# A change to a kernel

A Trainium2 kernel in raw Bass. Each change is traced through the code before it is run; then its result is given, and at the end why.

## The inputs

The reference program's inputs, by name, type and shape:

~~~text
x: float32 [6250, 256]
src: int32 [100000]
dst: int32 [100000]
edge_type_64: int32 [100000]
L0_gnn_query_emb: float32 [256]
L0_gnn_Wq: float32 [256, 256]
L0_gnn_bq: float32 [256]
L0_gnn_Wk: float32 [256, 256]
L0_gnn_bk: float32 [256]
L0_gnn_Wv: float32 [256, 256]
L0_gnn_bv: float32 [256]
L0_gnn_rel_w: float32 [64, 64]
L0_gnn_Wo: float32 [256, 256]
L0_gnn_bo: float32 [256]
L0_gnn_gamma: float32 [256]
L0_gnn_beta: float32 [256]
L0_mix_Wqkv: float32 [1536, 256]
L0_mix_Wout: float32 [256, 512]
L0_mix_bout: float32 [256]
L0_ffn_W1: float32 [256, 1024]
L0_ffn_b1: float32 [1024]
L0_ffn_Wg: float32 [1024, 8]
L0_ffn_bg: float32 [8]
L0_ffn_Wd: float32 [8, 1024, 256]
L0_ffn_bd: float32 [8, 256]
~~~

## The kernel

This version passes the check below. Parts that the changes do not touch are left out, as marked.

~~~python
import itertools
from contextlib import ExitStack
import numpy as np
import concourse.bass as bass
from concourse import mybir
F32 = mybir.dt.float32
BF16 = mybir.dt.bfloat16
I32 = mybir.dt.int32
ALU = mybir.AluOpType
ACT = mybir.ActivationFunctionType
AX_X = mybir.AxisListType.X
P = 128
C = 256
KC = C // P
N = 6250
E = 100000
QUAD = 4
NBLK = 52
NPAD = NBLK * P
XBLK = NBLK + 2
RBLK = 49
PBLK = 50
H, D = 4, 64
NREL = 64
MH, MD = 8, 64
MI = MH * MD
HID = 1024
HC = HID // P
NEXP = 8
EPS = 1e-5
WCAT = 3 * C + 2 * MI
TS_ROWS = 104
TS_COLS = 8
# ... lines 34 to 37 left out
    def __init__(self, eng, sem, base=0):
        self.eng, self.sem, self.base, self.n = eng, sem, base, 0
# ... lines 40 to 44 left out
def rows(ap, k):
    return ap.rearrange("(k p) f -> p k f", k=k)
def stage_weights(nc, A, M, R):
    with ExitStack() as ctx:
        sb = lambda name, shape, dt=F32: ctx.enter_context(nc.sbuf_tensor(name, shape, dt))
        sem = lambda name: ctx.enter_context(nc.semaphore(name))
# ... lines 51 to 64 left out
        wcat, bias = M["wcat"], M["bias"]
# ... lines 66 to 149 left out
def stage_project(nc, A, M, R):
    with ExitStack() as ctx:
        sb = lambda name, shape, dt=F32: ctx.enter_context(nc.sbuf_tensor(name, shape, dt))
        ps = lambda name, shape: ctx.enter_context(nc.psum_tensor(name, shape, F32))
        sem = lambda name: ctx.enter_context(nc.semaphore(name))
# ... lines 155 to 158 left out
        mv = sb("pmv", [P, 2])
# ... lines 160 to 176 left out
        t_ps = ps("pt_ps", [P, KC, P])
# ... lines 178 to 189 left out
        S = {n: sem("p_" + n) for n in names.split()}
        wcat, bias, q3 = M["wcat"], M["bias"], M["q3"]
# ... lines 192 to 195 left out
        TURNS = PBLK // 2
# ... lines 197 to 352 left out
            def turn(w, n):
                pe.wait_ge(S["xn_ready"], n + 1)
                pe.wait_ge(S["xnt_ready"], n)
                for k in range(KC):
                    ins = nc.tensor.transpose(t_ps[:, k, :], xn[:, w, k * P:(k + 1) * P], M["ident"][:])
                ins.then_inc(S["turned"], 1)
# ... lines 359 to 366 left out
                ins = nc.tensor.transpose(t_ps[:, k, :], xn[:, 0, k * P:(k + 1) * P], M["ident"][:])
# ... lines 368 to 385 left out
        sb = lambda name, shape, dt=F32: ctx.enter_context(nc.sbuf_tensor(name, shape, dt))
        sem = lambda name: ctx.enter_context(nc.semaphore(name))
# ... lines 388 to 413 left out
        S = {n: sem("t_" + n) for n in names.split()}
# ... lines 415 to 503 left out
SLOTS = 16
HALF = SLOTS // 2
GROUPS = 4
GROUP = SLOTS // GROUPS
TURNS_E = T // SLOTS
def stage_scores(nc, A, M, R):
    with ExitStack() as ctx:
        sb = lambda name, shape, dt=F32: ctx.enter_context(nc.sbuf_tensor(name, shape, dt))
        sem = lambda name: ctx.enter_context(nc.semaphore(name))
        kv = sb("s_kv", [P, SLOTS, 2 * C])
        index = sb("s_index", [P, GROUPS, GROUP], I32)
        local = sb("s_local", [P, 2, HALF * P], BF16)
        kind = sb("s_kind", [P, 2, GROUP * P], BF16)
# ... lines 517 to 519 left out
        part = sb("s_part", [P, 2, HALF, H])
        q_ps = [ctx.enter_context(nc.psum_tensor(f"s_q_ps{b}", [P, GROUP, C], F32)) for b in range(2)]
        rel_ps = [ctx.enter_context(nc.psum_tensor(f"s_rel_ps{b}", [P, 2 * GROUP, D], F32)) for b in range(2)]
        gathered = [sem(f"s_gathered{g}") for g in range(GROUPS)]
# ... lines 524 to 526 left out
        S = {n: sem("s_" + n) for n in names.split()}
# ... lines 528 to 580 left out
        def _(pool):
            with pool.Fori(0, TURNS_E) as i:
                for g in range(GROUPS):
# ... lines 584 to 588 left out
                    for b in range(GROUP):
                        last = g == GROUPS - 1
                        nc.gpsimd.indirect_dma_start(out=kv[:, g * GROUP + b, 0:C if last else 2 * C], out_offset=None,
                                                     in_=R["kv"].rearrange("n (a c) -> (n a) c", a=2) if last else R["kv"],
                                                     in_offset=bass.IndirectOffsetOnAxis(ap=index[:, g, b:b + 1], axis=0)
# ... lines 594 to 631 left out
        def _(pe):
            at_block = [pe.alloc_register(f"s_at{u}") for u in range(SLOTS)]
            with pe.Fori(0, TURNS_E) as i:
                regs = load_row(pe, at_block, M["blk"][0:1, bass.ds(i * SLOTS, SLOTS)], RBLK - 1)
                for g in range(GROUPS):
# ... lines 637 to 641 left out
                    for u in range(GROUP):
# ... lines 643 to 647 left out
                        half = slice(b * NREL, (b + 1) * NREL)
# ... lines 649 to 652 left out
def stage_softmax(nc, A, M, R):
    with ExitStack() as ctx:
        sb = lambda name, shape, dt=F32: ctx.enter_context(nc.sbuf_tensor(name, shape, dt))
        sem = lambda name: ctx.enter_context(nc.semaphore(name))
# ... lines 657 to 672 left out
        bank = [ctx.enter_context(nc.psum_tensor(f"m_bank{b}", [P, 4, P], F32)) for b in range(4)]
# ... lines 674 to 681 left out
        S = {n: sem("m_" + n) for n in names.split()}
# ... lines 683 to 719 left out
                ins = nc.tensor.transpose(small[0:H, j, 0:TS_ROWS], ends[:, j, :], M["ident"][0:TS_ROWS, 0:TS_ROWS])
# ... lines 721 to 723 left out
                ins = nc.tensor.transpose(small[0:TS_ROWS, j, 0:H], carry[:, j, :], M["ident"][0:H, 0:H])
# ... lines 725 to 808 left out
AGG = C + H
def stage_aggregate(nc, A, M, R):
    with ExitStack() as ctx:
        sb = lambda name, shape, dt=F32: ctx.enter_context(nc.sbuf_tensor(name, shape, dt))
        sem = lambda name: ctx.enter_context(nc.semaphore(name))
# ... lines 814 to 817 left out
        index = sb("a_index", [P, GROUP], I32)
# ... lines 819 to 824 left out
        S = {n: sem("a_" + n) for n in names.split()}
        POOL_TILES = (range(0, GROUP), range(GROUP, HALF))
        ACT_TILES = (range(GROUP, HALF), range(0, GROUP))
        sums = M["sums"]
# ... lines 829 to 842 left out
        def _(act):
# ... lines 844 to 848 left out
            with act.Fori(0, TURNS_E) as i:
                for h in range(2):
# ... lines 851 to 854 left out
                    nc.scalar.copy(ex[:, h].rearrange("p u h -> p (u h)"),
                                   M["scores"][:, bass.ds(hh, 1), :].rearrange("p a c -> p (a c)")).then_inc(S["ex_ready"], 1)
# ... lines 857 to 869 left out
        def _(pool):
            nc.gpsimd.memset(sums[:], 0.0).then_inc(S["zeroed"], 1)
            pool.wait_ge(S["started"], 1)
            def gather(turn):
                pool.wait_ge(S["index_ready"], turn + 1)
                pool.nop(nofuse=True)
                for b in range(GROUP):
                    nc.gpsimd.indirect_dma_start(out=v[:, 1, GROUP + b, :], out_offset=None,
                                                 in_=R["kv"].rearrange("n (a c) -> (n a) c", a=2),
                                                 in_offset=bass.IndirectOffsetOnAxis(ap=index[:, b:b + 1], axis=0)
                                                 ).then_inc(tail_in, 16)
# ... lines 881 to 902 left out
        def _(dve):
# ... lines 904 to 915 left out
            def add(h, i, regs):
                for u in range(HALF):
# ... lines 918 to 922 left out
                    at = (sums, odd)[u % 2][:, bass.ds(regs[h * HALF + u], 1), :].rearrange("p a c -> p (a c)")
                    nc.vector.tensor_tensor(at, at, sum_ps[u][:], ALU.add).then_inc(S["added"], 1)
# ... lines 925 to 929 left out
            with dve.Fori(0, TURNS_E - 1) as i:
                prepare(1, i * 2 + 1)
                regs = row(i)
# ... lines 933 to 936 left out
            regs = row(i)
# ... lines 938 to 957 left out
def load_row(eng, regs, row, most):
    eng.load(regs, row)
# ... lines 960 to 965 stand in the diff
        ps = lambda name, shape: ctx.enter_context(nc.psum_tensor(name, shape, F32))
        sem = lambda name: ctx.enter_context(nc.semaphore(name))
        wo = sb("n_wo", [P, KC, C])
        bo = sb("n_bo", [P, C])
# ... lines 970 to 977 stand in the diff
        xnt = sb("n_xnt", [P, 2, QUAD, KC * P])
# ... lines 979 to 986 stand in the diff
        rstd = sb("n_rstd", [P, 2, QUAD])
        wg = sb("h_wg", [P, HC, LANES])
        bg = sb("h_bg", [P, NEXP])
        fold = sb("h_fold", [P, NEXP])
        ht = sb("h_ht", [P, HC, QUAD * P])
        lt = sb("h_lt", [P, QUAD * P])
        swap_ps = [ps(f"n_swap_ps{b}", [P, 2, KC * P]) for b in range(2)]
        y_ps = ps("n_y_ps", [P, QUAD, C])
        h_ps = [ps(f"h_h_ps{b}", [P, QUAD * P]) for b in range(2)]
        l_ps = ps("h_l_ps", [P, QUAD * P])
        z_ps = ps("h_z_ps", [P, QUAD, NEXP])
        fixed_in = sem("n_fixed_in")
# ... lines 999 to 1028 stand in the diff
                sp.dma_start(xn[:, w, 0:n], quad(R["xn"], q)).then_inc(rest_in[w], 16)
                sp.dma_start(x[:, w, 0:n], quad(A["x"], q)).then_inc(rest_in[w], 16)
            load_v(0)
            sp.dma_start(wo[:], rows(A["L0_gnn_Wo"], KC)).then_inc(fixed_in, 16)
# ... lines 1033 to 1040 stand in the diff
            sp.wait_ge(S["padded"], 1)
# ... lines 1042 to 1057 stand in the diff
            nc.gpsimd.tensor_tensor(beta[:], beta[:], bout[:], ALU.add).then_inc(S["bias_ready"], 1)
            pool.wait_ge(S["bias_ready"], 1)
# ... lines 1060 to 1080 left out
            for s in range(NQ + 1):
                if s < NQ:
                    prepare_rest(s)
                if s + 1 < NQ:
                    prepare_v(s + 1)
                if s >= 1:
# ... lines 1087 to 1098 stand in the diff
                    act.wait_ge(S["h_done"], q * HC + c + 1)
                    if q >= 1 and c == 0:
# ... lines 1101 to 1107 stand in the diff
                act.wait_ge(S[f"mv{j}_ready"], q * QUAD + n)
# ... lines 1109 to 1122 stand in the diff
                    deviation(s - 2, 1)
# ... lines 1124 to 1136 stand in the diff
            graph = Steps(dve, S["g_steps"])
            second = Steps(dve, S["s_steps"])
# ... lines 1139 to 1142 left out
            nc.vector.tensor_reduce(fold[:], M["ident"][:].rearrange("p (j e) -> p e j", e=LANES)[:, 0:NEXP, :], AX_X,
                                    ALU.add).then_inc(S["folded"], 1)
            nc.vector.memset(M["logits"][:, RBLK:, :], 0.0).then_inc(S["rest_set"], 1)
# ... lines 1146 to 1150 left out
            def statistics(st, src, j, n):
                for b in range(n):
                    st.mark(nc.vector.bn_stats(stats[:, j, b, :], src[:, b, :]))
                st.settle()
                for b in range(n):
                    nc.vector.bn_aggr(mv[:, j, b, :], stats[:, j, b, :]).then_inc(S[f"mv{j}_ready"], 1)
# ... lines 1157 to 1160 left out
            def messages(q):
                w, n = q % 2, full(q)
                at = sums[:, q * QUAD:q * QUAD + n, 0:C]
                part = at.rearrange("p b (h d) -> p b h d", d=D)
# ... lines 1165 to 1168 left out
                nc.vector.tensor_tensor(v[:, w, 0:n], v[:, w, 0:n], at, ALU.add).then_inc(S["msg_ready"], 1)
            def graph_moments(q):
                w, n = q % 2, full(q)
                dve.wait_ge(S["y_done"], q + 1)
                dve.wait_ge(S["xn_ready"], q + 1)
                nc.vector.tensor_tensor(y[:, w, 0:n], y_ps[:, 0:n], xn[:, w, 0:n], ALU.add).then_inc(S["y_sum"], 1)
                dve.wait_ge(S["y_sum"], q + 1)
                statistics(graph, y[:, w], 0, n)
            def graph_norm(q):
                w, n = q % 2, full(q)
                inverse(graph, 0, q, n)
                for b in range(n):
                    ins = nc.vector.tensor_scalar(y[:, w, b, :], y[:, w, b, :], mv[:, 0, b, 0:1], rstd[:, 0, b:b + 1],
                                                  ALU.subtract, ALU.mult)
                ins.then_inc(S["y_normed"], 1)
# ... lines 1184 to 1201 stand in the diff
                n = full(q) * P
                dve.wait_ge(S["high_done"], q + 1)
                nc.vector.tensor_copy(lt[:, 0:n], l_ps[:, 0:n]).then_inc(S["l_copied"], 1)
            def read_logits(q):
                n = full(q)
                dve.wait_ge(S["l_done"], q + 1)
                nc.vector.tensor_tensor(M["logits"][:, q * QUAD:q * QUAD + n, :], z_ps[:, 0:n, :],
                                        bg[:, None, :].broadcast_to([P, n, NEXP]), ALU.add).then_inc(S["z_read"], 1)
# ... lines 1210 to 1224 left out
            dve.wait_ge(S["z_read"], NQ)
            dve.wait_ge(S["rest_set"], 1)
        @block.tensor
        def _(pe):
            pe.wait_ge(fixed_in, 80)
            def swap_bank(n):
# ... lines 1231 to 1239 stand in the diff
                                                      src[:, b, k * P:(k + 1) * P], M["ident"][:])
# ... lines 1241 to 1249 stand in the diff
                    for k in range(KC):
                        ins = nc.tensor.matmul(y_ps[:, b, :], turned[:, b, k * P:(k + 1) * P], wo[:, k, :],
                                               start=(k == 0), stop=(k == KC - 1))
                ins.then_inc(S["y_done"], 1)
# ... lines 1254 to 1260 stand in the diff
                                                   M["z"][:, k, :], start=(k == 0), stop=(k == KC - 1))
# ... lines 1262 to 1278 stand in the diff
                    pe.wait_ge(S["l_copied"], q)
                n = full(q) * P
                for j in range(HALF_C):
                    c = half * HALF_C + j
                    ins = nc.tensor.matmul(l_ps[j * LANES:(j + 1) * LANES, 0:n], wg[:, c, :], ht[:, c, 0:n],
                                           start=(half == 0), stop=(half == 1), skip_group_check=True)
                ins.then_inc(S[done], 1)
# ... lines 1286 to 1292 left out
            pe.wait_ge(S["gate_in"], 64)
            pe.wait_ge(S["folded"], 1)
            for s in range(NQ + 4):
                run = 0 <= s - 3 < NQ
                if s < NQ:
                    turn_messages(s)
# ... lines 1299 to 1320 stand in the diff
        sb = lambda name, shape, dt=F32: ctx.enter_context(nc.sbuf_tensor(name, shape, dt))
        sem = lambda name: ctx.enter_context(nc.semaphore(name))
        largest = sb("r_largest", [P, NBLK])
        prob = sb("r_prob", [P, NBLK, NEXP])
# ... lines 1325 to 1331 left out
        before = sb("r_before", [P, NEXP, NBLK])
# ... lines 1333 to 1349 left out
        expert = sb("r_expert", [P, NTILE])
# ... lines 1351 to 1355 left out
        CHUNK = 7
        chunks = range(0, RBLK, CHUNK)
        S = {n: sem("r_" + n) for n in names.split()}
        block = ctx.enter_context(nc.Block())
        @block.sync
        def _(sp):
            for e in range(NEXP):
                sp.dma_start(M["wd"][:, e], rows(A["L0_ffn_Wd"][e], HC)).then_inc(S["experts_in"], 16)
            sp.dma_start(M["bd"][:].rearrange("p e n -> p (e n)"), A["L0_ffn_bd"].rearrange("(a e) n -> a (e n)", a=1)
                         .broadcast_to([P, NEXP * C])).then_inc(S["experts_in"], 16)
            sp.wait_ge(S["experts_in"], 16 * (1 + NEXP))
# ... lines 1367 to 1388 left out
        def _(dve):
# ... lines 1390 to 1394 left out
            then(nc.vector.tensor_reduce(largest[:], M["logits"][:], AX_X, ALU.max))
            nc.vector.tensor_tensor(prob[:], M["logits"][:], by_node(largest), ALU.subtract).then_inc(S["shifted"], 1)
# ... lines 1397 to 1439 left out
            for lo in chunks:
                part = slice(lo, lo + CHUNK)
# ... lines 1442 to 1447 left out
            dve.wait_ge(S["tiles_hot"], len(chunks))
# ... lines 1449 to 1452 left out
            nc.vector.tensor_scalar(M["expert"][:], expert[0:1, :], -1.0, None, ALU.add).then_inc(S["expert_ready"], 1)
            st.mark(nc.vector.memset(M["near"][:], 0))
            dve.wait_ge(S["placed"], 1)
            st.mark(nc.vector.tensor_copy(M["weight"][:], perm_ps[:, 1, :]))
# ... lines 1457 to 1460 left out
            st.mark(nc.vector.tensor_copy(M["token"][:], id_f[:]))
            then(nc.vector.tensor_scalar(M["near"][:, 0:NTILE // QUAD, :].rearrange("p t b -> p (t b)"), id_f[:],
                                         float(N - 1), None, ALU.min))
            dve.wait_ge(S["expert_ready"], 1)
        @block.tensor
        def _(pe):
# ... lines 1467 to 1471 left out
            for c, lo in enumerate(chunks):
                pe.wait_ge(S["lanes_hot"], c + 1)
                pe.wait_ge(S["weighted"], c + 1)
                for b in range(lo, lo + CHUNK):
                    ins = nc.tensor.matmul(perm_ps[:].rearrange("p k t -> p (k t)"), lane_hot[:, b, :],
                                           placed_value[:, b].rearrange("p k t -> p (k t)"),
                                           start=(b == 0), stop=(b == RBLK - 1))
            ins.then_inc(S["placed"], 1)
def stage_experts(nc, A, M, R, out):
    with ExitStack() as ctx:
# ... lines 1482 to 1502 stand in the diff
                for s in (*gathered, *scattered, *S.values()):
                    pool.sem_clear(s)
# ... lines 1505 to 1627 stand in the diff
             "lane64": sb("lane64", [P, 1]), "col": sb("col", [P, P]),
             "bound": sb("bound", [P, NBLK]), "count": sb("count", [EROWS, NBLK]),
# ... lines 1630 to 1636 stand in the diff
            M["src"] = sbe("src", [P, TS_ROWS + 2, TS_COLS])
            M["local"] = sbe("local", [P, TS_ROWS, TS_COLS])
            M["segment"] = sbe("segment", [TS_ROWS, TS_COLS * P])
            M["scores"] = sbe("scores", [P, TS_ROWS, TS_COLS * H])
            with ExitStack() as queries:
                M["q3"] = queries.enter_context(nc.sbuf_tensor("q3", [P, NBLK, 3, C], BF16))
                with ExitStack() as project:
# ... lines 1644 to 1646 left out
                    stage_weights(nc, A, M, R)
                    stage_project(nc, A, M, R)
                stage_tiles(nc, A, M, R)
# ... lines 1650 to 1656 stand in the diff
                dbg(nc, M, R)
# ... lines 1658 to 1668 left out
def kernel(**inputs):
# ... lines 1670 to 1675 left out
    src, kind = arrays.pop("src"), arrays.pop("edge_type_64")
# ... lines 1677 to 1684 left out
    ins = {name: nc.dram_tensor(f"in_{name}", a.shape, mybir.dt.from_np(a.dtype), kind="ExternalInput").ap()
           for name, a in arrays.items()}
# ... lines 1687 to 1690 left out
~~~

## The check

Each version is built for the chip and then run in the instruction-level simulator with its race detector on. The run must end, and the outputs must be finite and agree with the reference within bounds. A version can fail by a data race, a semaphore race, a deadlock, NaN or inf, wrong values, a read of memory that it has not written, or a refusal by the build. The simulator fills memory that was never written with NaN and refuses most reads of bytes that still belong to an earlier tile.

## Change 1, to the kernel above

~~~diff
--- before.py
+++ after.py
@@ -960,6 +960,7 @@
     return [eng.snap(r, min_val=0, max_val=most) for r in regs]
 NQ = NBLK // QUAD
 LANES = 32
+HALF_C = HC // 2
 def stage_nodes(nc, A, M, R):
     with ExitStack() as ctx:
         sb = lambda name, shape, dt=F32: ctx.enter_context(nc.sbuf_tensor(name, shape, dt))
@@ -970,8 +971,8 @@
         gamma = sb("n_gamma", [P, C])
         beta = sb("n_beta", [P, C])
         bout = sb("n_bout", [P, C])
-        rden = sb("n_rden", [P, NBLK, H])
-        none = sb("n_none", [P, NBLK])
+        rden = sb("n_rden", [P, RBLK, H])
+        none = sb("n_none", [P, RBLK])
         v = sb("n_v", [P, 2, QUAD, C])
         x = sb("n_x", [P, 2, QUAD, C])
         xn = sb("n_xn", [P, 2, QUAD, C])
@@ -979,8 +980,12 @@
         y = sb("n_y", [P, 2, QUAD, C])
         z = sb("n_z", [P, 2, QUAD, C])
         turned = sb("n_turned", [P, QUAD, KC * P])
-        out = sb("n_out", [P, 2, QUAD, 2 * C])
+        x1 = sb("n_x1", [P, 2, QUAD, C])
+        x2 = sb("n_x2", [P, QUAD, C])
         x2t = sb("n_x2t", [P, 2, QUAD, KC * P])
+        hid = sb("h_hid", [P, 2, QUAD, HALF_C * P])
+        w1 = sb("h_w1", [P, KC, HID])
+        b1 = sb("h_b1", [P, HC])
         stats = sb("n_stats", [P, 2, QUAD, 6])
         mv = sb("n_mv", [P, 2, QUAD, 2])
         std = sb("n_std", [P, 2, QUAD])
@@ -999,30 +1004,37 @@
         v_in = [sem(f"n_v_in{w}") for w in range(2)]
         rest_in = [sem(f"n_rest_in{w}") for w in range(2)]
         stored = [sem(f"n_stored{w}") for w in range(2)]
+        hid_out = [sem(f"h_hid_out{w}") for w in range(2)]
         names = ("den_steps bias_ready v_ready xn_ready x_ready scaled msg_ready y_done y_sum y_normed y_scaled "
                  "x1_ready x2_ready mv0_ready mv1_ready std0_ready std1_ready g_steps s_steps swap_done swap_copied h_done gelu_done low_done "
                  "high_done l_copied l_done z_read padded gate_in folded rest_set")
         S = {n: sem("n_" + n) for n in names.split()}
         sums = M["sums"]
-        HALF_C = HC // 2
         full = lambda q: min(QUAD, RBLK - q * QUAD)
         halves = lambda q: [range(lo, min(lo + 2, full(q))) for lo in range(0, full(q), 2)]
-        swaps = list(itertools.accumulate([0] + [len(halves(s - d)) for s in range(NQ + 2) for d in range(3)
-                                                 if 0 <= s - d < NQ]))
-        kinds = [(s - d, d) for s in range(NQ + 2) for d in range(3) if 0 <= s - d < NQ]
-        swap_no = lambda q, d: swaps[kinds.index((q, d))]
+        uses = []
+        for step in range(NQ + 4):
+            here = lambda lag: 0 <= step - lag < NQ
+            uses += [("messages", step, m) for m in range(len(halves(step)))] if here(0) else []
+            uses += [("tokens", step - 4, c) for c in range(6, HC)] if here(4) else []
+            uses += [("mixer", step - 1, m) for m in range(len(halves(step - 1)))] if here(1) else []
+            uses += [("tokens", step - 3, c) for c in range(HALF_C)] if here(3) else []
+            uses += [("x2", step - 2, m) for m in range(len(halves(step - 2)))] if here(2) else []
+            uses += [("tokens", step - 3, c) for c in range(HALF_C, 6)] if here(3) else []
+        use_no = {use: n for n, use in enumerate(uses)}
+        after = lambda kind, q: use_no[kind, q, (HC if kind == "tokens" else len(halves(q))) - 1] + 1
         block = ctx.enter_context(nc.Block())
         quad = lambda ap, q: ap[q * QUAD * P:(q * QUAD + full(q)) * P, :].rearrange("(b p) c -> p b c", p=P)
         @block.sync
         def _(sp):
             def load_v(q):
                 if q >= 2:
-                    sp.wait_ge(S["swap_done"], swap_no(q - 2, 0) + len(halves(q - 2)))
+                    sp.wait_ge(S["swap_done"], after("messages", q - 2))
                 sp.dma_start(v[:, q % 2, 0:full(q)], quad(R["kv"][:, C:], q)).then_inc(v_in[q % 2], 16)
             def load_rest(q):
                 w, n = q % 2, full(q)
                 if q >= 2:
-                    sp.wait_ge(S["swap_done"], swap_no(q - 2, 1) + len(halves(q - 2)))
+                    sp.wait_ge(S["swap_done"], after("mixer", q - 2))
                     sp.wait_ge(S["y_scaled"], 2 * (q - 1))
                 sp.dma_start(xnt[:, w, 0:n], R["xnt"][q * QUAD:q * QUAD + n].rearrange("b p n -> p b n")
                              ).then_inc(rest_in[w], 16)
@@ -1033,8 +1045,8 @@
             for tile, name in ((bo, "L0_gnn_bo"), (gamma, "L0_gnn_gamma"), (beta, "L0_gnn_beta"), (bout, "L0_mix_bout")):
                 sp.dma_start(tile[:], A[name].rearrange("(a n) -> a n", a=1).broadcast_to([P, C])).then_inc(fixed_in, 16)
             load_rest(0)
-            sp.dma_start(M["w1"][:], rows(A["L0_ffn_W1"], KC)).then_inc(S["gate_in"], 16)
-            sp.dma_start(M["b1"][:], A["L0_ffn_b1"].rearrange("(c p) -> p c", p=P),
+            sp.dma_start(w1[:], rows(A["L0_ffn_W1"], KC)).then_inc(S["gate_in"], 16)
+            sp.dma_start(b1[:], A["L0_ffn_b1"].rearrange("(c p) -> p c", p=P),
                          allow_slow_non_contiguous=True).then_inc(S["gate_in"], 16)
             sp.dma_start(bg[:], A["L0_ffn_bg"].rearrange("(a n) -> a n", a=1).broadcast_to([P, NEXP])
                          ).then_inc(S["gate_in"], 16)
@@ -1042,16 +1054,25 @@
             sp.dma_start(wg[:, :, 0:NEXP], rows(A["L0_ffn_Wg"], HC)).then_inc(S["gate_in"], 16)
             load_v(1)
             load_rest(1)
-            for s in range(1, NQ + 2):
+            def store_hidden(q, half):
+                sp.wait_ge(S["swap_copied"], use_no["tokens", q, half * HALF_C + HALF_C - 1] + 1)
+                lo = C + half * HALF_C * P
+                sp.dma_start(quad(R["xh"][:, lo:lo + HALF_C * P], q), hid[:, half, 0:full(q)]).then_inc(hid_out[half], 16)
+            for s in range(1, NQ + 4):
                 if s + 1 < NQ:
                     load_v(s + 1)
                     load_rest(s + 1)
-                if s >= 2:
+                if s >= 4:
+                    store_hidden(s - 4, 1)
+                if 0 <= s - 2 < NQ:
                     q = s - 2
-                    sp.wait_ge(S["x2_ready"], q + 1)
-                    sp.dma_start(quad(R["x12"], q), out[:, q % 2, 0:full(q)]).then_inc(stored[q % 2], 16)
+                    sp.wait_ge(S["x1_ready"], q + 1)
+                    sp.dma_start(quad(R["xh"][:, 0:C], q), x1[:, q % 2, 0:full(q)]).then_inc(stored[q % 2], 16)
+                if 0 <= s - 3 < NQ:
+                    store_hidden(s - 3, 0)
             for w in range(2):
                 sp.wait_ge(stored[w], 16 * ((NQ + 1 - w) // 2))
+                sp.wait_ge(hid_out[w], 16 * NQ)
         @block.gpsimd
         def _(pool):
             pool.wait_ge(fixed_in, 80)
@@ -1087,12 +1108,21 @@
                     scale(s - 1)
         @block.scalar
         def _(act):
-            def swap_copy(q, d, to):
-                for k, part in enumerate(halves(q)):
-                    n = swap_no(q, d) + k
+            def swap_copy(kind, q, to):
+                for m, part in enumerate(halves(q)):
+                    n = use_no[kind, q, m]
                     act.wait_ge(S["swap_done"], n + 1)
                     nc.scalar.copy(to[:, part.start:part.stop, :], swap_ps[n % 2][:, 0:len(part), :]
                                    ).then_inc(S["swap_copied"], 1)
+            def tokens_copy(q, c):
+                n, half = use_no["tokens", q, c], c // HALF_C
+                at = c % HALF_C * P
+                if q >= 1:
+                    act.wait_ge(hid_out[half], 16 * q)
+                act.wait_ge(S["swap_done"], n + 1)
+                nc.scalar.copy(hid[:, half, 0:full(q), at:at + P],
+                               swap_ps[n % 2][:].rearrange("p a (u n) -> p (a u) n", n=P)[:, 0:full(q), :]
+                               ).then_inc(S["swap_copied"], 1)
             def gelu(q, chunks):
                 n = full(q) * P
                 for c in chunks:
@@ -1101,7 +1131,9 @@
                         act.wait_ge(S["low_done"], q)
                     if q >= 1 and c == HALF_C:
                         act.wait_ge(S["high_done"], q)
-                    nc.scalar.activation(ht[:, c, 0:n], h_ps[c % 2][:, 0:n], ACT.Gelu, bias=M["b1"][:, c:c + 1]
+                    if q >= 1:
+                        act.wait_ge(S["swap_done"], use_no["tokens", q - 1, c] + 1)
+                    nc.scalar.activation(ht[:, c, 0:n], h_ps[c % 2][:, 0:n], ACT.Gelu, bias=b1[:, c:c + 1]
                                          ).then_inc(S["gelu_done"], 1)
             def deviation(q, j):
                 n = full(q)
@@ -1109,14 +1141,17 @@
                 nc.scalar.activation(std[:, j, 0:n], mv[:, j, 0:n, 1], ACT.Sqrt, bias=M["eps"][:]
                                      ).then_inc(S[f"std{j}_ready"], 1)
             act.wait_ge(S["gate_in"], 64)
-            for s in range(NQ + 3):
-                run = 0 <= s - 3
+            for s in range(NQ + 4):
+                run = 0 <= s - 3 < NQ
                 if s < NQ:
                     if s >= 1:
                         act.wait_ge(S["y_done"], s)
-                    swap_copy(s, 0, turned)
-                if run:
-                    gelu(s - 3, range(0, 2))
+                    swap_copy("messages", s, turned)
+                for c in range(2):
+                    if run:
+                        gelu(s - 3, range(c, c + 1))
+                    if s >= 4:
+                        tokens_copy(s - 4, 6 + c)
                 if 0 <= s - 1 < NQ:
                     deviation(s - 1, 0)
                 if 0 <= s - 2 < NQ:
@@ -1124,13 +1159,17 @@
                 if 0 <= s - 1 < NQ:
                     if s >= 3:
                         act.wait_ge(S["x1_ready"], s - 2)
-                    swap_copy(s - 1, 1, z[:, (s - 1) % 2])
+                    swap_copy("mixer", s - 1, z[:, (s - 1) % 2])
                 if run:
-                    gelu(s - 3, range(2, 6))
+                    for c in range(2, 6):
+                        gelu(s - 3, range(c, c + 1))
+                        tokens_copy(s - 3, c - 2)
                 if 0 <= s - 2 < NQ:
-                    swap_copy(s - 2, 2, x2t[:, s % 2])
+                    swap_copy("x2", s - 2, x2t[:, s % 2])
                 if run:
-                    gelu(s - 3, range(6, HC))
+                    for c in range(6, HC):
+                        gelu(s - 3, range(c, c + 1))
+                        tokens_copy(s - 3, c - 2)
         @block.vector
         def _(dve):
             st = Steps(dve, S["den_steps"])
@@ -1184,18 +1223,19 @@
             def second_moments(q):
                 w, n = q % 2, full(q)
                 dve.wait_ge(S["y_scaled"], q * 2 + 2)
-                dve.wait_ge(S["swap_copied"], swap_no(q, 1) + len(halves(q)))
+                dve.wait_ge(S["swap_copied"], after("mixer", q))
                 if q >= 2:
                     dve.wait_ge(stored[w], q // 2 * 16)
-                    dve.wait_ge(S["swap_done"], swap_no(q - 2, 2) + len(halves(q - 2)))
-                nc.vector.tensor_tensor(out[:, w, 0:n, 0:C], z[:, w, 0:n], y[:, w, 0:n], ALU.add).then_inc(S["x1_ready"], 1)
+                nc.vector.tensor_tensor(x1[:, w, 0:n], z[:, w, 0:n], y[:, w, 0:n], ALU.add).then_inc(S["x1_ready"], 1)
                 dve.wait_ge(S["x1_ready"], q + 1)
-                statistics(second, out[:, w, :, 0:C], 1, n)
+                statistics(second, x1[:, w], 1, n)
             def second_norm(q):
                 w, n = q % 2, full(q)
                 inverse(second, 1, q, n)
+                if q >= 1:
+                    dve.wait_ge(S["swap_done"], after("x2", q - 1))
                 for b in range(n):
-                    ins = nc.vector.tensor_scalar(out[:, w, b, C:], out[:, w, b, 0:C], mv[:, 1, b, 0:1],
+                    ins = nc.vector.tensor_scalar(x2[:, b, :], x1[:, w, b, :], mv[:, 1, b, 0:1],
                                                   rstd[:, 1, b:b + 1], ALU.subtract, ALU.mult)
                 ins.then_inc(S["x2_ready"], 1)
             def copy_logits(q):
@@ -1231,9 +1271,9 @@
                 if n >= 2:
                     pe.wait_ge(S["swap_copied"], n - 1)
                 return swap_ps[n % 2]
-            def turn(q, d, src):
+            def turn(kind, q, src):
                 for m, part in enumerate(halves(q)):
-                    bank = swap_bank(swap_no(q, d) + m)
+                    bank = swap_bank(use_no[kind, q, m])
                     for b in part:
                         for k in range(KC):
                             ins = nc.tensor.transpose(bank[:, b - part.start, k * P:(k + 1) * P],
@@ -1241,9 +1281,9 @@
                     ins.then_inc(S["swap_done"], 1)
             def turn_messages(q):
                 pe.wait_ge(S["msg_ready"], q + 1)
-                turn(q, 0, v[:, q % 2])
+                turn("messages", q, v[:, q % 2])
             def graph(q):
-                pe.wait_ge(S["swap_copied"], swap_no(q, 0) + len(halves(q)))
+                pe.wait_ge(S["swap_copied"], after("messages", q))
                 if q >= 1:
                     pe.wait_ge(S["y_sum"], q)
                 for b in range(full(q)):
@@ -1254,7 +1294,7 @@
             def mixer(q):
                 pe.wait_ge(rest_in[q % 2], (q // 2 + 1) * 48)
                 for m, part in enumerate(halves(q)):
-                    bank = swap_bank(swap_no(q, 1) + m)
+                    bank = swap_bank(use_no["mixer", q, m])
                     for b in part:
                         for k in range(KC):
                             ins = nc.tensor.matmul(bank[:, b - part.start, :], xnt[:, q % 2, b, k * P:(k + 1) * P],
@@ -1262,17 +1302,23 @@
                     ins.then_inc(S["swap_done"], 1)
             def turn_x2(q):
                 pe.wait_ge(S["x2_ready"], q + 1)
-                turn(q, 2, out[:, q % 2, :, C:])
+                turn("x2", q, x2)
             def hidden(q, chunks):
                 n = full(q)
-                pe.wait_ge(S["swap_copied"], swap_no(q, 2) + len(halves(q)))
+                pe.wait_ge(S["swap_copied"], after("x2", q))
                 for c in chunks:
                     if q * HC + c >= 2:
                         pe.wait_ge(S["gelu_done"], q * HC + c - 1)
                     for k in range(KC):
-                        ins = nc.tensor.matmul(h_ps[c % 2][:, 0:n * P], M["w1"][:, k, c * P:(c + 1) * P],
+                        ins = nc.tensor.matmul(h_ps[c % 2][:, 0:n * P], w1[:, k, c * P:(c + 1) * P],
                                                x2t[:, q % 2, 0:n, k * P:(k + 1) * P], start=(k == 0), stop=(k == KC - 1))
                     ins.then_inc(S["h_done"], 1)
+            def turn_tokens(q, c):
+                pe.wait_ge(S["gelu_done"], q * HC + c + 1)
+                bank = swap_bank(use_no["tokens", q, c])[:].rearrange("p a n -> p (a n)")
+                for b in range(full(q)):
+                    ins = nc.tensor.transpose(bank[:, b * P:(b + 1) * P], ht[:, c, b * P:(b + 1) * P], M["ident"][:])
+                ins.then_inc(S["swap_done"], 1)
             def logits(q, half, done):
                 pe.wait_ge(S["gelu_done"], q * HC + (half + 1) * HALF_C)
                 if half == 0 and q >= 1:
@@ -1299,22 +1345,29 @@
                 if run:
                     hidden(s - 3, range(0, 1))
                 if s >= 4:
+                    turn_tokens(s - 4, 6)
                     logits(s - 4, 1, "high_done")
                 if run:
                     hidden(s - 3, range(1, 2))
+                if s >= 4:
+                    turn_tokens(s - 4, 7)
                 if s < NQ:
                     graph(s)
                 if 0 <= s - 1 < NQ:
                     mixer(s - 1)
                 if run:
-                    hidden(s - 3, range(2, 6))
+                    for c in range(2, 6):
+                        hidden(s - 3, range(c, c + 1))
+                        turn_tokens(s - 3, c - 2)
                     logits(s - 3, 0, "low_done")
                 if s >= 4:
                     collect(s - 4)
                 if 0 <= s - 2 < NQ:
                     turn_x2(s - 2)
                 if run:
-                    hidden(s - 3, range(6, HC))
+                    for c in range(6, HC):
+                        hidden(s - 3, range(c, c + 1))
+                        turn_tokens(s - 3, c - 2)
 NTILE = 56
 def stage_route(nc, A, M, R):
     with ExitStack() as ctx:
@@ -1482,21 +1535,19 @@
         sb = lambda name, shape, dt=F32: ctx.enter_context(nc.sbuf_tensor(name, shape, dt))
         sem = lambda name: ctx.enter_context(nc.semaphore(name))
         token, near, weight = M["token"], M["near"], M["weight"]
-        index = sb("e_index", [P, 2, QUAD], I32)
-        to = sb("e_to", [P, 2, QUAD], I32)
-        x12 = sb("e_x12", [P, 2, QUAD, 2 * C])
-        x2t = sb("e_x2t", [P, 2, QUAD, KC * P])
+        RING = 3
+        xh = sb("e_xh", [P, RING, QUAD, C + HID])
         ht = sb("e_ht", [P, 2, HC, QUAD * P])
         y = sb("e_y", [P, QUAD, C])
         res = sb("e_res", [P, 2, QUAD, C])
-        t_ps = ctx.enter_context(nc.psum_tensor("e_t_ps", [P, QUAD, KC * P], F32))
-        h_ps = [ctx.enter_context(nc.psum_tensor(f"e_h_ps{b}", [P, QUAD * P], F32)) for b in range(4)]
-        y_ps = ctx.enter_context(nc.psum_tensor("e_y_ps", [P, QUAD, C], F32))
-        gathered = [sem(f"e_gathered{w}") for w in range(2)]
+        t_ps = [ctx.enter_context(nc.psum_tensor(f"e_t_ps{b}", [P, QUAD * P], F32)) for b in range(4)]
+        y_ps = [ctx.enter_context(nc.psum_tensor(f"e_y_ps{w}", [P, QUAD, C], F32)) for w in range(2)]
+        gathered = [sem(f"e_gathered{r}") for r in range(RING)]
         scattered = [sem(f"e_scattered{w}") for w in range(2)]
-        names = "to_ready index_ready turned copied h_done gelu_done y_done biased res_done"
+        names = "turned copied y_done biased res_done"
         S = {n: sem("e_" + n) for n in names.split()}
         TURNS = NTILE // QUAD
+        got = lambda n: 16 * QUAD * (n // RING + 1)
         with nc.Block() as fresh:
             @fresh.gpsimd
             def _(pool):
@@ -1505,123 +1556,91 @@
         block = ctx.enter_context(nc.Block())
         @block.gpsimd
         def _(pool):
-            def gather(w, n):
-                pool.wait_ge(S["index_ready"], n)
-                pool.nop(nofuse=True)
+            def gather(n):
                 for b in range(QUAD):
-                    nc.gpsimd.indirect_dma_start(out=x12[:, w, b, :], out_offset=None, in_=R["x12"],
-                                                 in_offset=bass.IndirectOffsetOnAxis(ap=index[:, w, b:b + 1], axis=0)
-                                                 ).then_inc(gathered[w], 16)
-            def scatter(w, n, done):
-                pool.wait_ge(S["to_ready"], n)
-                pool.wait_ge(S["res_done"], done)
-                pool.nop(nofuse=True)
+                    nc.gpsimd.indirect_dma_start(out=xh[:, n % RING, b, :], out_offset=None, in_=R["xh"],
+                                                 in_offset=bass.IndirectOffsetOnAxis(ap=near[:, n, b:b + 1], axis=0)
+                                                 ).then_inc(gathered[n % RING], 16)
+            def scatter(n):
+                pool.wait_ge(S["res_done"], (n + 1) * QUAD)
                 for b in range(QUAD):
-                    nc.gpsimd.indirect_dma_start(out=out, out_offset=bass.IndirectOffsetOnAxis(ap=to[:, w, b:b + 1], axis=0),
-                                                 in_=res[:, w, b, :], in_offset=None, bounds_check=N - 1, oob_is_err=False
-                                                 ).then_inc(scattered[w], 16)
-            gather(0, 1)
-            gather(1, 2)
-            with pool.Fori(0, TURNS // 2 - 1) as i:
-                for w in range(2):
-                    pool.wait_ge(S["res_done"], (i * 2 + w + 1) * QUAD)
-                    gather(w, i * 2 + w + 3)
-                    scatter(w, i * 2 + w + 1, (i * 2 + w + 1) * QUAD)
-            for w in range(2):
-                scatter(w, TURNS - 1 + w, (TURNS - 1 + w) * QUAD)
+                    t = n * QUAD + b
+                    nc.gpsimd.indirect_dma_start(out=out, out_offset=bass.IndirectOffsetOnAxis(ap=token[:, t:t + 1], axis=0),
+                                                 in_=res[:, n % 2, b, :], in_offset=None, bounds_check=N - 1, oob_is_err=False
+                                                 ).then_inc(scattered[n % 2], 16)
+            for n in range(RING):
+                gather(n)
+            for n in range(TURNS):
+                if n + RING < TURNS:
+                    pool.wait_ge(S["res_done"], (n + 1) * QUAD)
+                    gather(n + RING)
+                scatter(n)
             for w in range(2):
                 pool.wait_ge(scattered[w], 16 * QUAD * (TURNS // 2))
         @block.scalar
         def _(act):
-            for w in range(2):
-                nc.scalar.copy(index[:, w, :], near[:, w, :]).then_inc(S["index_ready"], 1)
-            with act.Fori(0, TURNS // 2) as i:
-                for w in range(2):
-                    n = i * 2 + w
-                    act.wait_ge(S["turned"], n + 1)
-                    act.nop(nofuse=True)
-                    nc.scalar.copy(x2t[:, w], t_ps[:]).then_inc(S["copied"], 1)
-                    for c in range(HC):
-                        act.wait_ge(S["h_done"], n * HC + c + 1)
-                        nc.scalar.activation(ht[:, w, c, :], h_ps[c % 4][:], ACT.Gelu, bias=M["b1"][:, c:c + 1]
-                                             ).then_inc(S["gelu_done"], 1)
-                    act.wait_ge(scattered[w], i * (16 * QUAD))
-                    act.nop(nofuse=True)
-                    nc.scalar.copy(to[:, w, :], token[:, bass.ds(n * QUAD, QUAD)]).then_inc(S["to_ready"], 1)
-                    act.wait_ge(gathered[w], (i + 1) * (16 * QUAD))
-                    act.nop(nofuse=True)
-                    nc.scalar.copy(index[:, w, :], near[:, bass.ds(n + 2, 1), :].rearrange("p a b -> p (a b)")
-                                   ).then_inc(S["index_ready"], 1)
+            for n in range(TURNS):
+                for c in range(HC):
+                    act.wait_ge(S["turned"], n * HC + c + 1)
+                    if n >= 2:
+                        act.wait_ge(S["y_done"], (n - 1) * QUAD)
+                    nc.scalar.copy(ht[:, n % 2, c, :], t_ps[c % 4][:]).then_inc(S["copied"], 1)
         @block.vector
         def _(dve):
             at_expert = [dve.alloc_register(f"e_dve{b}") for b in range(QUAD)]
-            with dve.Fori(0, TURNS // 2) as i:
-                for w in range(2):
-                    n = i * 2 + w
-                    regs = load_row(dve, at_expert, M["expert"][0:1, bass.ds(n * QUAD, QUAD)], NEXP - 1)
-                    dve.wait_ge(scattered[w], i * (16 * QUAD))
-                    for b in range(QUAD):
-                        t = n * QUAD + b
-                        dve.wait_ge(S["y_done"], n * QUAD + b // 2 * 2 + 2)
-                        dve.wait_ge(S["res_done"], n * QUAD)
-                        dve.nop(nofuse=True)
-                        nc.vector.tensor_tensor(y[:, b, :], y_ps[:, b, :],
-                                                M["bd"][:, bass.ds(regs[b], 1), :].rearrange("p a n -> p (a n)"), ALU.add
-                                                ).then_inc(S["biased"], 1)
-                        dve.wait_ge(S["biased"], t + 1)
-                        dve.wait_ge(gathered[w], (i + 1) * (16 * QUAD))
-                        dve.nop(nofuse=True)
-                        nc.vector.scalar_tensor_tensor(out=res[:, w, b, :], in0=y[:, b, :], scalar=weight[:, bass.ds(t, 1)],
-                                                       in1=x12[:, w, b, 0:C], op0=ALU.mult, op1=ALU.add
-                                                       ).then_inc(S["res_done"], 1)
+            for n in range(TURNS):
+                w = n % 2
+                regs = load_row(dve, at_expert, M["expert"][0:1, n * QUAD:(n + 1) * QUAD], NEXP - 1)
+                dve.wait_ge(gathered[n % RING], got(n))
+                if n >= 2:
+                    dve.wait_ge(scattered[w], n // 2 * (16 * QUAD))
+                if n >= 1:
+                    dve.wait_ge(S["res_done"], n * QUAD)
+                for b in range(QUAD):
+                    t = n * QUAD + b
+                    dve.wait_ge(S["y_done"], t + 1)
+                    nc.vector.tensor_tensor(y[:, b, :], y_ps[w][:, b, :],
+                                            M["bd"][:, bass.ds(regs[b], 1), :].rearrange("p a n -> p (a n)"), ALU.add
+                                            ).then_inc(S["biased"], 1)
+                    dve.wait_ge(S["biased"], t + 1)
+                    nc.vector.scalar_tensor_tensor(out=res[:, w, b, :], in0=y[:, b, :], scalar=weight[:, t:t + 1],
+                                                   in1=xh[:, n % RING, b, 0:C], op0=ALU.mult, op1=ALU.add
+                                                   ).then_inc(S["res_done"], 1)
         @block.tensor
         def _(pe):
-            def turn(w, n, got):
-                pe.wait_ge(gathered[w], got)
-                pe.wait_ge(S["copied"], n)
-                for b in range(QUAD):
-                    for k in range(KC):
-                        ins = nc.tensor.transpose(t_ps[:, b, k * P:(k + 1) * P], x12[:, w, b, C + k * P:C + (k + 1) * P],
-                                                  M["ident"][:])
-                ins.then_inc(S["turned"], 1)
-            def hidden(w, n):
-                pe.wait_ge(S["copied"], n + 1)
-                for c in range(HC):
-                    pe.wait_ge(S["gelu_done"], n * HC + max(c - 3, 0))
-                    for k in range(KC):
-                        ins = nc.tensor.matmul(h_ps[c % 4][:], M["w1"][:, k, c * P:(c + 1) * P],
-                                               x2t[:, w, :, k * P:(k + 1) * P], start=(k == 0), stop=(k == KC - 1))
-                    ins.then_inc(S["h_done"], 1)
+            def turn(n, chunks):
+                for c in chunks:
+                    use = n * HC + c
+                    if use >= 4:
+                        pe.wait_ge(S["copied"], use - 3)
+                    for b in range(QUAD):
+                        ins = nc.tensor.transpose(t_ps[c % 4][:, b * P:(b + 1) * P],
+                                                  xh[:, n % RING, b, C + c * P:C + (c + 1) * P], M["ident"][:])
+                    ins.then_inc(S["turned"], 1)
             at_expert = [pe.alloc_register(f"e_pe{b}") for b in range(QUAD)]
-            def down(w, n):
-                regs = load_row(pe, at_expert, M["expert"][0:1, bass.ds(n * QUAD, QUAD)], NEXP - 1)
-                pe.wait_ge(S["gelu_done"], (n + 1) * HC)
-                pe.wait_ge(S["biased"], n * QUAD)
-                pe.nop(nofuse=True)
+            pe.wait_ge(gathered[0], got(0))
+            turn(0, range(HC))
+            for n in range(TURNS):
+                regs = load_row(pe, at_expert, M["expert"][0:1, n * QUAD:(n + 1) * QUAD], NEXP - 1)
+                pe.wait_ge(S["copied"], (n + 1) * HC)
+                if n >= 2:
+                    pe.wait_ge(S["biased"], (n - 1) * QUAD)
                 for b in range(QUAD):
                     for c in range(HC):
-                        ins = nc.tensor.matmul(y_ps[:, b, :], ht[:, w, c, b * P:(b + 1) * P],
+                        ins = nc.tensor.matmul(y_ps[n % 2][:, b, :], ht[:, n % 2, c, b * P:(b + 1) * P],
                                                M["wd"][:, bass.ds(regs[b], 1), c, :].rearrange("p a n -> p (a n)"),
                                                start=(c == 0), stop=(c == HC - 1))
                     ins.then_inc(S["y_done"], 1)
-            turn(0, 0, 16 * QUAD)
-            with pe.Fori(0, TURNS // 2 - 1) as i:
-                for w in range(2):
-                    n = i * 2 + w
-                    hidden(w, n)
-                    turn(1 - w, n + 1, (i + w + 1) * (16 * QUAD))
-                    down(w, n)
-            hidden(0, TURNS - 2)
-            turn(1, TURNS - 1, (TURNS // 2) * (16 * QUAD))
-            down(0, TURNS - 2)
-            hidden(1, TURNS - 1)
-            down(1, TURNS - 1)
+                    if n + 1 < TURNS:
+                        if b == 0:
+                            pe.wait_ge(gathered[(n + 1) % RING], got(n + 1))
+                        turn(n + 1, range(2 * b, 2 * b + 2))
 def build(nc, A, out, dbg=None):
     dram = lambda name, shape, dt=F32: nc.dram_tensor(name, shape, dt).ap()
     R = {"xn": dram("xn_d", (NPAD, C)), "xnt": dram("xnt_d", (NBLK, P, KC * P)), "kv": dram("kv_d", (PBLK * P, 2 * C)),
          "blk": dram("blk_d", (T,), I32),
          "local": dram("local_d", (TS_ROWS + 2, TS_COLS * P), BF16), "type": dram("type_d", (TS_ROWS + 2, TS_COLS * P), BF16),
-         "v": dram("v_d", (TS_ROWS, P, TS_COLS * C)), "x12": dram("x12_d", (RBLK * P, 2 * C))}
+         "v": dram("v_d", (TS_ROWS, P, TS_COLS * C)), "xh": dram("xh_d", (RBLK * P, C + HID))}
     with ExitStack() as ctx:
         sb = lambda name, shape, dt=F32: ctx.enter_context(nc.sbuf_tensor(name, shape, dt))
         M = {"ones": sb("ones", [P, P]), "eps": sb("eps", [P, 1]), "ident": sb("ident", [P, P]), "lane": sb("lane", [P, 1]),
@@ -1630,7 +1649,7 @@
              "rel3": sb("rel3", [P, 3, D], BF16),
              "dots": sb("dots", [P, MH // 2, P]),
              "blk": sb("blk", [1, T], I32),
-             "w1": sb("w1", [P, KC, HID]), "b1": sb("b1", [P, HC]), "logits": sb("logits", [P, NBLK, NEXP])}
+             "logits": sb("logits", [P, NBLK, NEXP])}
         M["softmax_steps"] = 41
         with ExitStack() as edge_part:
             sbe = lambda name, shape, dt=F32: edge_part.enter_context(nc.sbuf_tensor(name, shape, dt))
@@ -1650,7 +1669,7 @@
                 stage_scores(nc, A, M, R)
             M["z"] = sbe("z", [P, KC, C])
             stage_softmax(nc, A, M, R)
-            M["sums"] = sbe("sums", [P, NBLK, AGG])
+            M["sums"] = sbe("sums", [P, RBLK, AGG])
             stage_aggregate(nc, A, M, R)
             stage_nodes(nc, A, M, R)
             if dbg is not None:
~~~

### Trace

1. Hunks in order.
- `HALF_C` becomes global (4).
- `rden`, `none` shrink from 52 to 49 blocks.
- `out` splits into `x1` (two slots) and `x2` (one); new `hid`; `w1`, `b1` local.
- New `hid_out[2]`; the `uses` list numbers `swap_ps` uses, now with "tokens".
- SP: renumbered waits, `store_hidden`, `x1` stored into `R["xh"]`.
- ACT: `tokens_copy`, a new gelu wait, loop to `NQ + 4`.
- DVE: `x1`, `x2` waits.
- PE: `turn_tokens` into `swap_ps`.
- Experts: `xh` ring of 3, `t_ps` ×4, `y_ps` ×2, static loops, index copies removed.
- Build: `xh_d` (6272, 1280); `sums` shrinks to 49 blocks.

2. Numbering. NQ = 13; `full(12)` = 1. Order within step s: messages(s), tokens(s-4, 6..7), mixer(s-1), tokens(s-3, 0..3), x2(s-2), tokens(s-3, 4..5). PE issues `turn_messages`, `turn_tokens(s - 4, 6)`, `(s - 4, 7)`, `mixer`, tokens 0..3 (c-2 for c = 2..5), `turn_x2`, tokens 4..5: identical. ACT copies in the same order. Step 0: uses 0-1; step 1: 2-5; step 2: 6-11; step 3: messages 12-13, mixer 14-15, tokens 16-19, x2 20-21, tokens 22-23; step 4: messages 24-25, tokens(0, 6..7) 26-27. Step 16 holds only tokens(12, 6..7), issued by both engines under `s >= 4`. Both counters therefore follow `use_no`.

3. Swap banks. Each `swap_ps` is 2×256×4 = 2 KiB, one bank; a token use fills 4×128 columns. Could PE overwrite a bank ACT still reads? `swap_bank` waits `swap_copied >= n - 1`, the copy of use n-2; ACT waits `swap_done >= n + 1`. Closed both ways.

4. PE/ACT cycle? Step 3: PE hidden(0,2) needs `gelu_done` 1 and `swap_copied` for x2(0), copied in step 2. `turn_tokens(0,0)` needs gelu 1 and copy 14. ACT runs gelu(0,2), met by `h_done` 3, then copy 16. Step 4: ACT runs copies 24-25, gelu(1,0) (needs `h_done` 9, `low_done` 1, `swap_done` 17), copy 26, gelu(1,1), copy 27. PE runs hidden(1,0), use 26 (needs gelu 7 and copy 24), `logits(0,1)`, hidden(1,1) (gelu 8), use 27. Every need is produced earlier on the other engine. gelu(1,4) waits `high_done` 1, raised before hidden(1,1).

5. `ht` reuse. Does gelu(q,c) overwrite `ht[:, c]` under the new transposes of q-1? `act.wait_ge(S["swap_done"], use_no["tokens", q - 1, c] + 1)` orders it; for c = 6, q = 1 the value 27 is reached early in step 4. Reads are covered by `pe.wait_ge(S["gelu_done"], q * HC + c + 1)`.

6. `hid` and stores. `store_hidden(0,0)` waits `swap_copied >= 20` (copy 19); `store_hidden(0,1)` waits 28. `tokens_copy(1, c)` waits `hid_out[half] >= 16`, the store of q = 0. The next store on that semaphore needs those copies, so one DMA is in flight per semaphore; the Trainium skill, "DMA: Bandwidth & Descriptors", requires this for a count of 16 to mean landed data. Can SP block before a store ACT needs? SP step 5 runs `load_v(6)` (messages(4)), `load_rest(6)` (mixer(4) in PE step 5, `y_scaled` 10), `store_hidden(1,1)`, the `x1` store, `store_hidden(2,0)`. In ACT step 5, tokens(1,6) needs store (0,1) and tokens(2,0) needs store (1,0), both SP step 4; tokens(2,4) needs store (1,1), behind `load_rest(6)` only. The increments of `y_scaled` are left out; its wait is unchanged. Final counts: 16×13 = 208 per half.

7. `x1`, `x2`, `x2t`. The `x1` store waits `x1_ready`; the rewrite waits `stored[w] >= q // 2 * 16`. The removed `swap_done` wait guarded the x2 half of `out`, and its successor `after("x2", q - 1)` guards the single `x2`; x2(q-1) is turned one PE step before x2(q) is needed. Does `second_moments(q)` overwrite `x1[:, w]` while `second_norm(q-2)` reads it? Its wait `after("mixer", q)` covers ACT's copy of x2(q-2) in step q, which follows that norm via `x2_ready`. `x2t[:, s % 2]` is rewritten after `swap_done` of x2(s-2), which PE issues after hidden(s-4); the matmul order holds by the Trainium skill, "PSUM — Partial Sum Buffer", which says matmuls complete in program order.

8. Shrunk `sums`, `rden`, `none`. The printed use `sums[:, q * QUAD:q * QUAD + n` ends at 49. The bound of the aggregate registers and lines 1139-1168 are left out; the scores stage bounds `blk` by `RBLK - 1`.

9. Nodes SBUF. Added: `hid` 16384, `w1` and `b1` 8224 (removed from `M`, same size). Removed: `out` 16384 against 12288, `sums` 3×260×4 = 3120. Net about +9 KiB; the total cannot be formed from the printed lines. PSUM there is unchanged.

10. Experts space. PSUM: 4 banks plus 2×2 banks = 8. SBUF: `xh` 61440, `ht` 32768, `y` 4096, `res` 8192, against the former 16384 + 8192 + 32768 + 4096 + 8192; with `wd` 65536 and `bd` 8192 about 180 KB, after the edge tensors are freed.

11. Gathers. `R["xh"]` rows 0..6271 are written in all 1280 columns, and `near` is capped at N-1. `near[:, n, b:b + 1]` is written for n < 14 in the route block. The dtypes of `near` and `token` are left out. Can gather(n+3) overwrite a slot under PE? `res_done >= (n+1)*4` follows `y_done`, which follows `copied >= (n+1)*8`, which follows turn(n). `got(3)` = 128: four more DMAs, issued only once the first four were consumed.

12. `t_ps`, `ht`. PE waits `copied >= use - 3`, ACT waits `turned`. ACT at n = 2 waits `y_done >= 4`, freeing `ht[:, 0]`; this was met in turn 0, so turn(2) inside PE turn 1 proceeds.

13. `y_ps` banks. `y_ps[w]` is [P, 4, 256] fp32: each b takes 1 KiB, so b = 0, 1 share a bank and b = 2, 3 share a bank. The removed wait was `n * QUAD + b // 2 * 2 + 2`, which held the read of b = 0 until b = 1 was done. The new wait is `dve.wait_ge(S["y_done"], t + 1)`. Turn 0: after `y_done` = 1, DVE reads `y_ps[0][:, 0, :]`, bytes 0-1023. PE meanwhile runs `turn(1, range(0, 2))`, then the eight matmuls into `y_ps[0][:, 1, :]`, bytes 1024-2047 of the same bank, all 128 partitions. Does any PE wait order them behind the read? `gathered[1]` comes from Pool; `copied >= use - 3` comes from ACT, which never waits on DVE; `biased` is waited only at n >= 2 and only for turn n-2. Nothing links the read to those writes. The Trainium skill, "PSUM — Partial Sum Buffer", states that two engines on one bank and quadrant collide even at disjoint columns. The pair recurs at b = 2/3 and in every turn.

14. Remainder. `res` is guarded by `scattered[w] >= n // 2 * 64`, `y` by `res_done >= n * QUAD`, `y_ps[w]` across turns by `biased`.

15. Weighing. The nodes stage closes on printed lines; space and the shrunk tensors stay open risks without evidence. The unordered DVE read and PE write in one `y_ps` bank exists on every schedule from experts turn 0. The forecast is a PSUM bank conflict.

Verdict before the run: it fails with a data race (chance of passing: 17 in 100).

### Result

The version failed with a data race.

~~~text
PsumBankConflict: PSUM bank conflict (core 0): DVE READ(e_y_ps0) and the earlier PE WRITE(e_y_ps0) both use PSUM bank 4, partitions 0-31, and nothing orders them: the earlier instruction is PE instruction #7884 and engine DVE is only synchronized with PE instructions through #7870.
Prior Instruction I-8054 :  PE Matmult out=[dt.float32@e_y_ps0_set+256:[[1024, 128], [1, 256]]] in=[dt.float32@wd_set:R[PE_tmp_8052][[16384, 128], [1, 256]], dt.float32@e_ht_set+2688:[[8192, 128], [1, 128]]] start_tensor_calc=False stop_tensor_calc=False tile_size=(128, 128) tile_position=(0, 0) 
Current Instruction I-7183 : DVE TensorTensor out=[dt.float32@e_y_set:[[1024, 128], [1, 256]]] in=[dt.float32@e_y_ps0_set:[[1024, 128], [1, 256]], dt.float32@bd_set:R[DVE_tmp_7188][[2048, 128], [1, 256]]] op=AluOpType.add  update:S[e_biased]++1
~~~

## Trying a fix

Step 13 found this. PE #7884 writes `e_y_ps0_set+256` from `e_ht_set+2688` = 5 × 512 + 128, so `b` = 1, `c` = 5. DVE, synchronized only through #7870, reads `b` = 0. The wait `t + 1` must cover both users of the bank.

~~~diff
--- before.py
+++ after.py
@@ -1599,5 +1599,5 @@
                 for b in range(QUAD):
                     t = n * QUAD + b
-                    dve.wait_ge(S["y_done"], t + 1)
+                    dve.wait_ge(S["y_done"], n * QUAD + b // 2 * 2 + 2)
                     nc.vector.tensor_tensor(y[:, b, :], y_ps[w][:, b, :],
                                             M["bd"][:, bass.ds(regs[b], 1), :].rearrange("p a n -> p (a n)"), ALU.add
~~~

The wait counts 2, 2, 4, 4 within turn 0, so each read follows every write of its bank; `biased` still guards reuse of `y_ps[w]` two turns later. A deadlock is unlikely: between `b` = 0 and `b` = 1 PE needs only `gathered` of turn n + 1 and ACT copies, which rest on earlier turns. Later turns, the final scatters and the output values remain unproven, yet their waits recount cleanly, so a pass is likely. Chance of passing: 86 in 100.

The patched version passed the check.

The run confirms that the one changed wait closes the conflict and that no further fault shows in the build or the simulator; the patched version was not run on a chip. It cures the fault: the reads of b = 0 and b = 2 now follow both groups of their bank. Given up is that these two reads may start before the second group of the bank is done, and so beside the transposes that PE issues between the two groups; the rest of the change stands. The printed code shows no second place to mend.

## Why change 1 failed

The rule that decides the case is the PSUM page's, which step 13 cites: two engines must be ordered per bank and quadrant, even at disjoint columns. The original kernel was protected by `n * QUAD + b // 2 * 2 + 2`, which counts both groups of a bank. A chip would be harmed when the accesses overlap: that page reports `PSUM_COLLISION`, status 1004 and wrong reads (not run).

The trace in hindsight. Step 13 decided it, with the right pair. One slip in step 6: store (1,1) is "behind `load_rest(6)` only"; it also follows `load_v(6)` and its own `swap_copied` wait for tokens(1,7). The conclusion there stands. Step 8 calls lines 1139-1168 left out, but only 1139-1142, 1146-1150, 1157-1160 and 1165-1168 are; the `sums` slice that it quotes is printed inside that range. Steps 6, 8, 9 and 11 rested on left-out lines (`y_scaled` increments, aggregate bounds, the SBUF total, index dtypes), so step 15 goes too far where it says that the nodes stage closes on printed lines. The patched version differs from the failing one only in the `y_done` wait, and it passed, which settles those doubts for the build and the simulator. The trace named no second fault, and none showed.

To carry over. When a change alters a wait beside a PSUM access, compute which slices share a bank and a 32-partition quadrant. Check that any two accesses there by different engines among PE, DVE and ACT are ordered, in either direction, reads and writes alike, even where their columns are disjoint.
